# A change to a kernel

A Trainium2 kernel in raw Bass. Each change is traced through the code before it is run; then its result is given, and at the end why.

## The inputs

The reference program's inputs, by name, type and shape:

~~~text
x: float32 [32, 128, 512]
ctx_512: float32 [32, 128, 128]
g_xattn: float32 [1]
g_ffn: float32 [1]
L0_ffn_Wr: float32 [512, 7]
L0_ffn_br: float32 [7]
L0_ffn_gate_bias: float32 [7]
L0_ffn_Wup: float32 [7, 512, 512]
L0_ffn_bup: float32 [7, 512]
L0_ffn_Wgate: float32 [7, 512, 512]
L0_ffn_bgate: float32 [7, 512]
L0_ffn_Wdown: float32 [7, 512, 512]
L0_ffn_bdown: float32 [7, 512]
L0_ffn_Wsu: float32 [512, 512]
L0_ffn_bsu: float32 [512]
L0_ffn_Wsg: float32 [512, 512]
L0_ffn_bsg: float32 [512]
L0_ffn_Wsd: float32 [512, 512]
L0_ffn_bsd: float32 [512]
~~~

## The kernel

This version passes the check below. Parts that the changes do not touch are left out, as marked.

~~~python
import concourse.bass as bass
from concourse import mybir
from contextlib import ExitStack
import numpy as np
F32 = mybir.dt.float32
F16 = mybir.dt.float16
I32 = mybir.dt.int32
ALU = mybir.AluOpType
ACT = mybir.ActivationFunctionType
AX = mybir.AxisListType
P = 128
NB = 32
HID = 512
KT = HID // P
CTX = 128
NH = 32
NKV = 8
D = HID // NH
UNITS = 4
HPU = NH // UNITS
BLK = NH // 2
E_R = 7
E_ALL = 8
TT = 256
# ... lines 25 to 27 left out
STRIP = 2 * D
VW = STRIP
HPG = NH // NKV
# ... lines 31 to 35 left out
R_COLS = SLOT_TILES * TT // P
# ... lines 37 to 42 left out
def need(eng, sem, value):
    if isinstance(value, int) and value <= 0:
        return
    eng.wait_ge(sem, value)
def program(nc, a, out):
    ctx = ExitStack()
    phase = ExitStack()
    with ctx:
        def sb(name, shape, dt, where=ctx):
            return where.enter_context(nc.sbuf_tensor(name, shape, dt))
        def sem(name):
            return ctx.enter_context(nc.semaphore(name))
        wsc = nc.dram_tensor("wsc", (E_ALL * KT, 3, P, 2 * HID), F16, kind="Internal").ap()
        xnd = nc.dram_tensor("xnd", (NB * P, 2 * HID), F16, kind="Internal").ap()
        ysl = nc.dram_tensor("ysl", (SH_B0 * TT, HID), F32, kind="Internal").ap()
        X = sb("X", [P, NB, HID], F32)
        id16 = sb("id16", [P, P], F16)
        id32 = sb("id32", [P, P], F32)
        tri = sb("tri", [P, P], F16)
        one16 = sb("one16", [P, P], F16)
# ... lines 63 to 73 left out
        wrs = sb("wrs", [P, 2, KT, E_R], F16)
# ... lines 75 to 82 left out
        lane = sb("lane", [P, P], F16)
        slot_i = sb("slot_i", [P, 3, 2, NB], I32)
        slot_f = sb("slot_f", [P, 2, 2, NB], F32)
        ixr = sb("ixr", [P, 2, 2], I32)
        ixf = sb("ixf", [P, 4, 2], I32)
        msum = sb("msum", [P, NB, 8], F16)
        mx = sb("mx", [P, NB], F32)
        rev8 = sb("rev8", [P, 8], F32)
        sel = sb("sel", [P, 2, NB], F32)
        ex = sb("ex", [P, 2, NB], F32)
        e8 = sb("e8", [P, 6, 8], F32)
        i8 = sb("i8", [P, 2, 8], I32)
        it = sb("it", [P, SLOT_TILES], F32)
        ef = sb("ef", [P, 2, SLOT_TILES], F32)
        with ExitStack() as second:
            def sm(name, shape, dt):
                return sb(name, shape, dt, second)
            x2n = sm("x2n", [P, 4, HID], F32)
            xhl = sm("xhl", [P, 4, 2, HID], F16)
            xhT = sm("xhT", [P, 2, 2 * KT, P], F16)
            gate = sm("gate", [P, NB, 8], F32)
            bia = sm("bia", [P, NB, 8], F32)
            oh = sm("oh", [P, 2, NB, 8], F32)
            r1 = sm("r1", [P, NB, 8], F32)
            r2 = sm("r2", [P, NB, 8], F32)
            r3 = sm("r3", [P, NB, 8], F32)
            rnk = sm("rnk", [P, NB, 8], F32)
        with ExitStack() as third:
            row1h = sb("row1h", [P, 2, NB, P], F16, third)
            col1h = sb("col1h", [P, 2, NB, R_COLS], F16, third)
        yg = sb("yg", [P, 4, 2, HID], F32)
        ys = sb("ys", [P, 2, HID], F32)
        ob = sb("ob", [P, 4, HID], F32)
        def sa(name, shape, dt):
            return sb(name, shape, dt, phase)
        C = sa("C", [P, NB, NKV * D], F32)
        xn32 = sa("xn32", [P, 2, HID], F32)
        qx = sa("qx", [P, 2, HPG, NKV, 2, D], F16)
# ... lines 121 to 127 stand in the diff
        rec = sa("rec", [P, 2, NH // 2], F32)
        att = sa("att", [P, 2, HID], F32)
        wst = sa("wst", [P, 2, 3, HID], F32)
        whl = sa("whl", [P, 2, 3, 2, HID], F16)
        phase.close()
        wb = sb("wb", [P, 2, 3, KT, 2, HID], F16)
        bb = sb("bb", [P, 2, 2, KT], F32)
        bd = sb("bd", [P, 2, HID], F32)
        xs = sb("xs", [P, 2, 2, 2 * HID], F16)
        xT = sb("xT", [P, 2, 2, KT, TT], F16)
        u32 = sb("u32", [P, 2, KT, TT], F32)
        uhl = sb("uhl", [P, 2, KT, TT], F16)
        sl = sb("sl", [P, KT, TT], F32)
        g32 = sb("g32", [P, KT, TT], F32)
        ghl = sb("ghl", [P, 2, KT, TT], F16)
        yb = sb("yb", [P, 2, 2, HID], F32)
        PS = [ctx.enter_context(nc.psum_tensor(f"PS{i}", [P, 2, 512], F32)) for i in range(4)]
# ... lines 145 to 157 stand in the diff
        w_out = [sem(f"w_out{j}") for j in range(2)]
        x2_out = [sem(f"x2_out{j}") for j in range(4)]
        wl_in = [[sem(f"wl_in{l}{j}") for j in range(2)] for l in range(3)]
        bi_in = [sem(f"bi_in{j}") for j in range(2)]
        xs_in = [sem(f"xs_in{j}") for j in range(2)]
        xg_in = [sem(f"xg_in{j}") for j in range(2)]
        y_out = [sem(f"y_out{j}") for j in range(2)]
        scat = [sem(f"scat{j}") for j in range(2)]
        yg_in = [sem(f"yg_in{j}") for j in range(2)]
        ys_in = [sem(f"ys_in{j}") for j in range(2)]
        added = [sem(f"added{j}") for j in range(2)]
        o_out = [sem(f"o_out{j}") for j in range(2)]
        block = ctx.enter_context(nc.Block())
        Mb, Tb = PS[0], PS[1]
        Rb = PS[2]
        Ob = PS[3]
        Rb16 = [Rb[:, j, :].bitcast(F16).rearrange("p (n c) -> p n c", c=P) for j in range(2)]
        AT = Ob[:, 0, :]
        Obv = Ob[:, 1, :].rearrange("p (h c) -> p h c", c=VW)
# ... lines 177 to 182 stand in the diff
                body(b // 2, b % 2, b)
            with eng.Fori(0, (NB - 8) // 4) as i:
                for k in range(4):
                    body(2 * i + 2 + k // 2, k % 2, k)
            for b in range(NB - 4, NB):
                body(b // 2, b % 2, b % 4)
        def follow(half, par, quad, n):
            b = par + n
            if isinstance(half, int) and 2 * half + b >= NB:
                return None
            return half + b // 2, b % 2, (quad + n) % 4
        def number(half, par):
            return 2 * half + par
        def loads(half):
            if isinstance(half, int):
                return min(max(1, half - SH_A // 2 + 2), SLOT_TILES // 2 + 2)
            return half - SH_A // 2 + 2
        def tokens(half, shared=None):
            if shared is None:
                shared = not SH_A // 2 <= half < SH_B0 // 2
            if not shared:
                return xg_in, 32 * (half - SH_A // 2 + 1)
            late = isinstance(half, int) and half < SH_A // 2 or shared == "early"
            return xs_in, 32 * (half + 1 if late else half - SLOT_TILES // 2 + 1)
        def over_tiles(tile):
            first, second = SH_A // 2, SH_B0 // 2
            peeled = [0], [first - 1], [second - 1, second], [N_TILES // 2 - 1]
            loops = [(lambda h: 1, lambda h: tokens(h, "early")), (loads, lambda h: tokens(h, False)),
                     (lambda h: loads(N_TILES), lambda h: tokens(h, "late"))]
            for n, halves in enumerate(peeled):
                for half in halves:
                    for par in range(2):
                        tile(half, par, loads, tokens)
                if n < 3:
                    yield halves[-1] + 1, peeled[n + 1][0], *loops[n]
        @block.sync
        def _(sp):
            def load_w(b, par):
                sp.dma_start(wst[:, par, :, :], a["wall"][b]).then_inc(w_in[par], 16)
            xv = a["x"].rearrange("b p d -> p b d")
            n = NB // XC
            ctxv = a["ctx"].rearrange("b t d -> t b d")
            def load_rows(cs):
                for c in cs:
                    sp.dma_start(X[:, c * n:(c + 1) * n, :], xv[:, c * n:(c + 1) * n, :]).then_inc(x_in[c], 16)
            load_rows([0])
            sp.dma_start(C[:, 0:n, :], ctxv[:, 0:n, :]).then_inc(c_in[0], 16)
            load_w(0, 0)
            load_w(1, 1)
            sp.dma_start(gts[:, 0:1], a["g_xattn"].unsqueeze(0).to_broadcast([P, 1])).then_inc(S["const_in"], 16)
            sp.dma_start(gts[:, 1:2], a["g_ffn"].unsqueeze(0).to_broadcast([P, 1])).then_inc(S["const_in"], 16)
            sp.dma_start(brb[:, :], a["br"].unsqueeze(0).to_broadcast([P, E_R])).then_inc(S["const_in"], 16)
# ... lines 235 to 240 stand in the diff
                sp.dma_start(wsc[bass.ds(b, 1)].rearrange("o l p r -> (o p) l r"),
# ... lines 242 to 257 stand in the diff
            def other(i):
                return {"cond": sp.value_load(chg[0:1, bass.ds(i, 1)], min_val=0, max_val=1)}
            def load_layer(l, e, par, cond):
                sp.dma_start(wb[:, par, l, :, :, :].rearrange("p k h c -> p k (h c)"),
                             wsc.rearrange("(e k) l p r -> e l p k r", k=KT)[bass.ds(e, 1), l].rearrange("o p k r -> (o p) k r"), **cond).then_inc(wl_in[l][par], 16)
            def load_bias(e, par, cond):
                sp.dma_start(bb[:, par, :, :].rearrange("p l k -> p (l k)"),
                             a["bcol"][bass.ds(e, 1)].rearrange("o p r -> (o p) r"), **cond).then_inc(bi_in[par], 16)
                sp.dma_start(bd[:, par, :], a["bdown"][bass.ds(e, 1), :].to_broadcast([P, HID]), **cond).then_inc(bi_in[par], 16)
            def store_y(i, par):
                sp.wait_ge(S["y_ready"], 2 * i + 2)
                sp.dma_start(ysl[bass.ds(i * TT, TT), :].rearrange("(t p) c -> p t c", p=P), yb[:, par, :, :]).then_inc(y_out[par], 16)
            def load_x(i, par, b):
                need(sp, S["xt_done"], 2 * i - 2)
                for t in range(2):
                    sp.dma_start(xs[:, par, t, :], xnd[bass.ds((b + t) * P, P), :]).then_inc(xs_in[par], 16)
            always = {}
            def first_layer(l, par):
                load_layer(l, E_R, par, always)
                if l == 0:
                    load_bias(E_R, par, always)
            def store_x2(i):
                for r in range(4):
                    sp.wait_ge(S["x2l_ready"], 4 * i + r + 1)
                    sp.dma_start(xnd[bass.ds((4 * i + r) * P, P), :], xhl[:, r, :, :].rearrange("p h c -> p (h c)")).then_inc(x2_out[r], 16)
            store_x2(0)
            store_w(NB // 2 - 1, 1, True)
            store_x2(1)
            sp.wait_ge(S["x1_ready"], NB)
            for par in range(2):
                sp.wait_ge(w_out[par], 16 * (NB // 2))
            for l in range(3):
                first_layer(l, 0)
                store_x2(l + 2)
            with sp.Fori(5, NB // 4 - 1) as i:
                store_x2(i)
            for r in range(4):
# ... lines 295 to 306 left out
            def turn(i, par, cond2, cond3, xb=None):
                e2 = expert(i + 2)
                k2 = cond2(i + 2)
                if cond3 is not None:
# ... lines 311 to 314 left out
                if xb is not None:
                    load_x(i + 2, par, xb)
                if cond3 is not None:
# ... lines 318 to 334 left out
            def early_row(n, par):
                need(sp, S["shared_in"], 2 * n + par - 1)
# ... lines 337 to 367 left out
        def _(g):
            cp = [0]
            def link(ins):
                cp[0] += 1
                ins.then_inc(S["chainp"], 1)
# ... lines 373 to 376 left out
            link(g.memset(one16[:, :], 1.0))
# ... lines 378 to 380 left out
            g.tensor_copy(id16[:, :], id32[:, :]).then_inc(S["id_ready"], 1)
            g.affine_select(out=tri[:, :], in_=one16[:, :], compare_op=ALU.is_gt, fill=0.0, base=0,
# ... lines 383 to 394 left out
            def values(half, par, quad):
                b = 2 * half + par
                need(g, S["pv_done"], 2 * (b - 3))
                if not isinstance(half, int):
                    g.nop(nofuse=True)
                g.tensor_copy(Va[:, quad, :, 0:D], C[:, bass.ds(b, 1), :].rearrange("p o (h d) -> p (o h) d", d=D)).then_inc(S["va_ready"], 1)
            def rstd1(c):
# ... lines 402 to 406 left out
                link(g.tensor_tensor(ln[:, 3, bs], ln[:, 4, bs], mhalf[:, 0:1].to_broadcast([P, CHUNK]), ALU.pow))
# ... lines 408 to 413 left out
            def split_kq(half, par):
                b = 2 * half + par
                cv = C[:, bass.ds(b, 1), :].rearrange("p o (h d) -> p (o h) d", d=D)
                need(g, S["tk_done"], b - 1)
                g.wait_ge(S["kh_ready"], b + 1)
                if not isinstance(half, int):
# ... lines 420 to 423 left out
                xv = xn32[:, par, :].rearrange("p (k m d) -> p k m d", m=HPG, d=D)
                g.tensor_tensor(qx[:, par, :, :, 1, :].rearrange("p m k d -> p k m d"), xv,
                                qx[:, par, :, :, 0, :].rearrange("p m k d -> p k m d"), ALU.subtract).then_inc(S["q_split"], 1)
            def residual(half, par):
                b = 2 * half + par
                g.wait_ge(S["att_ready"], 2 * b + 2)
                xv = X[:, bass.ds(b, 1), :].rearrange("p o c -> p (o c)")
                g.tensor_tensor(xv, xv, att[:, par, :], ALU.add).then_inc(S["x1_ready"], 1)
# ... lines 432 to 442 left out
            def body(half, par, quad):
                start = isinstance(half, int) and number(half, par) == 0
                pv = (half - 1, 1) if par == 0 else (half, 0)
                after = follow(half, par, quad, 2)
                later = follow(half, par, quad, 3)
                if not start:
                    weights_lo(*pv)
                if after is not None:
                    values(*after)
                if later is not None:
                    split_kq(*later[:2])
                if isinstance(half, int) and number(half, par) < len(CHUNKS_IN):
                    for c in CHUNKS_IN[number(half, par)]:
                        rstd1(c)
                if not start:
                    residual(*pv)
                if isinstance(half, int) and number(half, par) == 1:
# ... lines 460 to 487 left out
            def fetch(n):
                for par in range(2):
                    if not isinstance(n, int):
# ... lines 491 to 504 left out
        def _(act):
            act.wait_ge(S["id_ready"], 1)
            act.wait_ge(S["ln1_ready"], 1)
            def high(half, par):
                b = 2 * half + par
                need(act, S["tk_done"], b - 1)
                cv = C[:, bass.ds(b, 1), :].rearrange("p o (h d) -> p (o h) d", d=D)
                act.activation(kx[:, par, 0, :, :, :], cv.unsqueeze(2).to_broadcast([P, NKV, 2, D]), ACT.Copy).then_inc(S["kh_ready"], 1)
                need(act, S["tq_done"], b - 1)
                act.activation(qx[:, par, :, :, 0, :].rearrange("p m k d -> p k m d"),
                               X[:, bass.ds(b, 1), :].rearrange("p o (k m d) -> p (o k) m d", m=HPG, d=D),
# ... lines 516 to 520 left out
            def exps(half, par, u):
                n = UNITS * (2 * half + par) + u
                need(act, S["pv_done"], 2 * (2 * half + par) + u // 2 - 1)
                act.wait_ge(S["t_done"], n + 1)
                act.activation(Pt[:, u, :, :].rearrange("p h s -> p (h s)"), Tb[:, :, :].rearrange("p o c -> p (o c)"), ACT.Exp,
                               scale=float(D) ** -0.5).then_inc(S["exp_done"], 1)
            def evac_o(half, par, hf):
                b = 2 * half + par
                act.wait_ge(S["pv_done"], 2 * b + hf + 1)
                need(act, S["otr_done"], 2 * b + hf - 1)
                act.activation(oT[:, hf, :], AT, ACT.Copy).then_inc(S["oT_ready"], 1)
            def weights_hi(half, par):
                b = 2 * half + par
                act.wait_ge(S["w64_ready"], b + 1)
                if not (isinstance(b, int) and b < 2):
# ... lines 536 to 548 left out
            def body(half, par, quad):
                after = follow(half, par, quad, 2)
                start = isinstance(half, int) and number(half, par) == 0
                later = follow(half, par, quad, 3)
                exps(half, par, 0)
                if isinstance(half, int) and number(half, par) == 1:
                    act.wait_ge(c_in[1], 16)
                if isinstance(half, int) and 2 * half + par + 3 < NB:
                    act.wait_ge(S["ln1_ready"], min(XC, (number(half, par) + 3) // CHUNK + 1))
                if later is not None:
                    high(*later[:2])
                exps(half, par, 1)
                if after is not None:
# ... lines 562 to 588 left out
            def evac_x(i, par):
                act.wait_ge(S["xt_done"], 2 * i + 1)
                need(act, S["l1_done"], 2 * i - 2)
                act.activation(xT[:, par, :, :, 0:P], PS[3][:, 0, :].bitcast(F16).rearrange("p (h k c) -> p h k c", h=2, k=KT),
                               ACT.Copy).then_inc(S["xTa_ready"], 1)
            def up_out(i, par, n_loads):
                for hf in range(2):
                    act.wait_ge(S["l1_done"], 2 * i + hf + 1)
                    if hf == 0:
                        act.wait_ge(bi_in[par], 32 * n_loads)
                        need(act, S["g_ready"], 2 * i - 2)
                    for m in range(2 * hf, 2 * hf + 2):
                        ins = act.activation(u32[:, par, m, :], PS[0][:, hf, bass.ds((m % 2) * TT, TT)], ACT.Identity,
                                             bias=bb[:, par, 0, m:m + 1], scale=1.0 / WS)
                    ins.then_inc(S["u_ready"], 1)
            def gate_out(i, par):
                for hf in range(2):
                    act.wait_ge(S["l2_done"], 2 * i + hf + 1)
                    need(act, S["g_ready"], 2 * i - 1 + hf)
                    for m in range(2 * hf, 2 * hf + 2):
                        ins = act.activation(sl[:, m, :], PS[1][:, hf, bass.ds((m % 2) * TT, TT)], ACT.Silu,
                                             bias=bb[:, par, 1, m:m + 1], scale=1.0 / WS)
                    ins.then_inc(S["s_ready"], 1)
# ... lines 612 to 615 left out
            def tile(half, par, loads_of, tokens_of):
                i = 2 * half + par
                last = isinstance(i, int) and i == N_TILES - 1
# ... lines 619 to 628 left out
        def _(v):
            cv = [0]
            def link(ins):
                cv[0] += 1
                ins.then_inc(S["chain"], 1)
                v.wait_ge(S["chain"], cv[0])
            n = NB // XC
            def stats1(c):
                v.wait_ge(x_in[c], 16)
                for b in range(c * n, (c + 1) * n):
                    ins = v.bn_stats(st1[:, b, :], X[:, b, :])
                link(ins)
                for b in range(c * n, (c + 1) * n):
                    ins = v.bn_aggr(mv1[:, b, :], st1[:, b, :])
                return ins
            def rstd(mv, t, bs):
                link(v.reciprocal(t[:, 3, bs], t[:, 2, bs]))
                link(v.tensor_scalar(t[:, 4, bs], mv[:, bs, 1], EPS, None, ALU.add))
                link(v.tensor_tensor(t[:, 4, bs], t[:, 4, bs], t[:, 3, bs], ALU.mult))
                link(v.tensor_tensor(t[:, 4, bs], t[:, 4, bs], t[:, 3, bs], ALU.mult))
                link(v.tensor_scalar(t[:, 4, bs], t[:, 4, bs], -0.5, 1.5, ALU.mult, ALU.add))
                link(v.tensor_tensor(t[:, 0, bs], t[:, 4, bs], t[:, 3, bs], ALU.mult))
                return v.scalar_tensor_tensor(out=t[:, 1, bs], in0=mv[:, bs, 0], scalar=-1.0, in1=t[:, 0, bs], op0=ALU.mult, op1=ALU.mult)
            def chunk1(c):
                stats1(c).then_inc(S["var1"], 1)
            chunk1(0)
            v.wait_ge(S["ln1_ready"], 1)
            def low_router():
                v.wait_ge(S["wrh_ready"], 1)
                v.tensor_tensor(wrs[:, 1, :, :], wr32[:, :, :], wrs[:, 0, :, :], ALU.subtract).then_inc(S["wrs_ready"], 1)
            def norm1(half, par):
                b = 2 * half + par
                need(v, S["q_split"], b - 1)
                v.tensor_scalar(xn32[:, par, :], X[:, bass.ds(b, 1), :].rearrange("p o c -> p (o c)"), ln[:, 0, bass.ds(b, 1)],
                                ln[:, 1, bass.ds(b, 1)], ALU.mult, ALU.add).then_inc(S["xn_ready"], 1)
            def evac_k(half, par, quad):
                b = 2 * half + par
                v.wait_ge(S["tk_done"], b + 1)
# ... lines 667 to 676 stand in the diff
                v.reciprocal(rec[:, hf, :], Obv[:, :, D]).then_inc(S["rec_done"], 1)
                v.wait_ge(S["rec_done"], 2 * b + hf + 1)
                need(v, S["x1_ready"], b - 1)
                v.scalar_tensor_tensor(out=att[:, par, hf * 256:(hf + 1) * 256].rearrange("p (h d) -> p h d", d=D), in0=Obv[:, :, 0:D],
                                       scalar=tg[:, 0:1], in1=rec[:, hf, :].unsqueeze(2).to_broadcast([P, NH // 2, D]),
                                       op0=ALU.mult, op1=ALU.mult).then_inc(S["att_ready"], 1)
            def stats2(half, par):
                b = 2 * half + par
                v.wait_ge(S["x1_ready"], b + 1)
                v.bn_stats(st2[:, bass.ds(b, 1), :].rearrange("p o c -> p (o c)"),
                           X[:, bass.ds(b, 1), :].rearrange("p o c -> p (o c)")).then_inc(S["st2_ready"], 1)
            def weights64(half, par):
                v.wait_ge(w_in[par], 16 * (half + 1))
                v.tensor_scalar(wst[:, par, :, :], wst[:, par, :, :], WS, None, ALU.mult).then_inc(S["w64_ready"], 1)
            norm1(0, 0)
            norm1(0, 1)
            v.wait_ge(S["wr_in"], 16)
            v.tensor_scalar(wr32[:, :, :], wr32[:, :, :], WS, None, ALU.mult).then_inc(S["wrs_ready"], 1)
            evac_k(0, 0, 0)
            evac_k(0, 1, 1)
            norm1(1, 0)
            maxes(0, 0, 0)
# ... lines 699 to 706 stand in the diff
                after = follow(half, par, quad, 2)
                pv = (half - 1, 1) if par == 0 else (half, 0)
                start = isinstance(half, int) and number(half, par) == 0
                later = follow(half, par, quad, 3)
                chunks = ()
                if isinstance(half, int) and number(half, par) < len(CHUNKS_IN):
                    chunks = CHUNKS_IN[number(half, par)]
                if isinstance(half, int) and later is not None:
                    v.wait_ge(S["ln1_ready"], min(XC, number(*later[:2]) // CHUNK + 1))
                if later is not None:
                    norm1(*later[:2])
                if nx is not None:
                    maxes(*nx[:2], 1)
                if not start:
                    normalise(*pv, 0)
                if after is not None:
                    evac_k(*after)
                if len(chunks) > 0:
                    chunk1(chunks[0])
                if nx is not None:
                    maxes(*nx[:2], 2)
# ... lines 728 to 743 stand in the diff
                for b in range(bs.start, bs.stop):
                    ins = v.bn_aggr(mv2[:, b, :], st2[:, b, :])
                ins.then_inc(S["var2"], 1)
                v.wait_ge(S["std2"], n)
                v.wait_ge(S["var2"], n)
                rstd(mv2, ln2, bs).then_inc(S["ln2_ready"], 1)
                v.wait_ge(S["ln2_ready"], n)
            normalise(NB // 2 - 1, 1, 0)
            stats2(NB // 2 - 1, 0)
            stats_to(1, slice(0, NB - 1))
            def norm2(b, k):
                need(v, S["x2l_ready"], b - 3)
                v.tensor_scalar(x2n[:, k, :], X[:, bass.ds(b, 1), :].rearrange("p o c -> p (o c)"), ln2[:, 0, bass.ds(b, 1)],
                                ln2[:, 1, bass.ds(b, 1)], ALU.mult, ALU.add).then_inc(S["x2n_ready"], 1)
            def evac_x2(b, k):
                v.wait_ge(S["t2_done"], b + 1)
                need(v, S["gate_done"], b - 1)
                v.tensor_copy(xhT[:, k % 2, :, :], Rb16[k % 2]).then_inc(S["x2T_ready"], 1)
            for b in range(3):
                norm2(b, b)
            normalise(NB // 2 - 1, 1, 1)
            stats2(NB // 2 - 1, 1)
            stats_to(2, slice(NB - 1, NB))
            v.wait_ge(S["whi_ready"], NB)
            v.wait_ge(S["wlo_ready"], NB - 1)
            v.tensor_tensor(whl[:, 1, :, 1, :], wst[:, 1, :, :], whl[:, 1, :, 0, :], ALU.subtract).then_inc(S["wlo_ready"], 1)
            def four(i, last):
                for k in range(4):
                    if not (last and k > 0):
                        norm2(4 * i + k + 3, (k + 3) % 4)
                    evac_x2(4 * i + k, k)
            four(0, False)
            with v.Fori(1, NB // 4 - 1) as i:
                four(i, False)
            four(NB // 4 - 1, True)
            def over_b(ap):
                return ap.unsqueeze(1).to_broadcast([P, NB, ap.shape[-1]])
            def over_e(ap):
                return ap.unsqueeze(2).to_broadcast([P, NB, 8])
# ... lines 783 to 790 left out
            def choose():
# ... lines 792 to 804 left out
                v.tensor_tensor(sel[:, :, :], sel[:, :, :], mx[:, :].unsqueeze(1).to_broadcast([P, 2, NB]), ALU.subtract).then_inc(S["rt_sel"], 1)
            def place():
# ... lines 807 to 814 left out
                while s < NB:
                    link(v.tensor_copy(dst[:, 0:s, :], src[:, 0:s, :]))
                    link(v.tensor_tensor(dst[:, s:NB, :], src[:, s:NB, :], src[:, 0:NB - s, :], ALU.add))
                    src, dst, s = dst, (r3 if dst is r2 else r2), 2 * s
# ... lines 819 to 841 left out
            def one_hots(bs):
                for k in range(2):
                    for b in bs:
                        v.tensor_scalar(row1h[:, k, b, :], lane[:, :], slot_f[:, 0, k, b:b + 1], None, ALU.is_equal)
                        ins = v.tensor_scalar(col1h[:, k, b, :], lane[:, 0:R_COLS], slot_f[:, 1, k, b:b + 1], tok[:, b:b + 1],
                                              ALU.is_equal, ALU.mult)
                ins.then_inc(S["hot_ready"], 1)
            def tables(ends):
# ... lines 850 to 853 left out
                link(v.tensor_tensor(prb[:, :, :], ex[:, :, :], mx[:, :].unsqueeze(1).to_broadcast([P, 2, NB]), ALU.mult))
# ... lines 855 to 865 left out
            def evac_x(i, par):
                v.wait_ge(S["xt_done"], 2 * i + 2)
                need(v, S["l1_done"], 2 * i - 2)
                v.tensor_copy(xT[:, par, :, :, P:TT], PS[3][:, 1, :].bitcast(F16).rearrange("p (h k c) -> p h k c", h=2, k=KT)).then_inc(S["xTv_ready"], 1)
            def split_u(i, par):
                for hf in range(2):
                    ms = slice(2 * hf, 2 * hf + 2)
                    v.wait_ge(S["u_ready"], 2 * i + hf + 1)
                    need(v, S["l2_done"], 2 * i)
# ... lines 875 to 877 left out
            def gating(i, par):
                for hf in range(2):
# ... lines 880 to 883 left out
                    need(v, S["l3_done"], 2 * i)
# ... lines 885 to 887 left out
            def down_out(i, par, stored):
                for t in range(2):
                    v.wait_ge(S["l3_done"], 2 * i + t + 1)
                    if t == 0:
                        need(v, y_out[par], 16 * stored)
# ... lines 893 to 897 left out
            def add_routed(n, par):
                for k in range(2):
                    for t in range(2):
# ... lines 901 to 908 left out
                        else:
                            v.wait_ge(S["cx"], 4 * n + 2 * par + t + 1)
                            if t == 0:
                                need(v, o_out[par], 16 * n)
# ... lines 913 to 919 left out
            def tile(half, par, stored, early=None, late=None, hots=None):
                i = 2 * half + par
                last = isinstance(i, int) and i == N_TILES - 1
                first = isinstance(i, int) and i == 0
# ... lines 924 to 928 left out
                if late is not None and not (isinstance(late, int) and late == 0):
# ... lines 930 to 932 left out
                if hots is not None:
                    one_hots(hots)
                if early is not None:
# ... lines 936 to 940 left out
                if late is not None:
                    for t in range(2):
                        v.wait_ge(S["y_ready"], 2 * i + t + 1)
                        add_shared(EARLY + 2 * late + t, yb[:, par, t, :])
                    add_routed(late, 0)
            for par in range(2):
                tile(0, par, 0)
            for j in range(4):
                v.wait_ge(x2_out[j], 16 * (NB // 4))
            for h in range(1, SH_A // 2 - 1):
                for par in range(2):
                    n = NB // HOT_TILES
                    c = 2 * (h - 1) + par
                    tile(h, par, h, hots=range(c * n, c * n + n))
            v.wait_ge(S["idT"], 1)
            v.tensor_scalar(idx[:, :], PS[2][:, 0, 0:R_COLS], float(MID), None, ALU.add).then_inc(S["idx_ready"], 1)
            for par in range(2):
                tile(SH_A // 2 - 1, par, SH_A // 2 - 1)
            with v.Fori(SH_A // 2, (SH_A + EARLY) // 2) as h:
                for par in range(2):
                    tile(h, par, h, early=2 * h + par - SH_A)
            with v.Fori((SH_A + EARLY) // 2, SH_B0 // 2) as h:
                for par in range(2):
                    tile(h, par, h)
            for par in range(2):
                tile(SH_B0 // 2, par, SH_B0 // 2, late=par)
            with v.Fori(SH_B0 // 2 + 1, N_TILES // 2 - 1) as h:
                for par in range(2):
                    tile(h, par, SH_B0 // 2, late=2 * h + par - SH_B0)
            for par in range(2):
                tile(N_TILES // 2 - 1, par, SH_B0 // 2, late=N_TILES - 2 + par - SH_B0)
            add_routed(NB // 4 - 1, 1)
        @block.tensor
        def _(pe):
            pe.wait_ge(S["id_ready"], 4)
            pe.wait_ge(S["vone"], 5)
            def tr_k(half, par):
# ... lines 978 to 983 stand in the diff
                ins.then_inc(S["tk_done"], 1)
            def tr_q(half, par):
                b = 2 * half + par
                pe.wait_ge(S["q_split"], b + 1)
                need(pe, S["qT_ready"], b)
                for g in range(2):
                    for m in range(HPG):
                        ins = pe.transpose(Rq[:, g, m, :], qx[:, par, m, 4 * g:4 * g + 4, :, :].rearrange("p k r d -> p (k r d)"), id16[:, :])
                ins.then_inc(S["tq_done"], 1)
            def strip(u, odd, rows):
                s = u % 2 * 2 + odd
                return slice(STRIP * s, STRIP * s + rows)
            def scores_max(half, par, quad, u):
                b = number(half, par)
                pe.wait_ge(S["kT_ready"], b + 1)
                pe.wait_ge(S["qT_ready"], b + 1)
                need(pe, S["max_done"], UNITS * b + u)
                for m in range(HPG):
                    for w, rows in ((0, STRIP), (1, D)):
                        for odd in range(2):
                            part = strip(u, odd, rows)
                            ins = pe.matmul(Mb[:, odd, m * P:(m + 1) * P], qT[part, quad, u // 2, m, :], kT[part, quad, w, u // 2, :],
                                            start=w == 0, stop=w == 1)
# ... lines 1007 to 1013 stand in the diff
                        part = strip(u, odd, rows)
# ... lines 1015 to 1024 stand in the diff
                pe.wait_ge(S["exp_done"], UNITS * b + 2 * hf + 2)
                pe.wait_ge(S["va_ready"], b + 1)
                need(pe, S["oT_ready"], 2 * b + hf)
                for c in range(4):
                    u, odd = 2 * hf + c // 2, c % 2
                    heads = Pt[:, u, odd * HPG:(odd + 1) * HPG, :].rearrange("p m s -> p (m s)")
                    ins = pe.matmul(AT[VW * c:VW * (c + 1), :], Va[:, quad, 4 * hf + c, :], heads, start=True, stop=True)
                ins.then_inc(S["pv_done"], 1)
            def tr_o(half, par, hf):
                b = 2 * half + par
                pe.wait_ge(S["oT_ready"], 2 * b + hf + 1)
                need(pe, S["att_ready"], 2 * b + hf)
# ... lines 1037 to 1047 stand in the diff
                after = follow(half, par, quad, 2)
                start = isinstance(half, int) and number(half, par) == 0
                pv = (*((half - 1, 1) if par == 0 else (half, 0)), (quad - 1) % 4)
                scores_T(half, par, quad, 0)
                if nx is not None:
                    scores_max(*nx, 1)
                if not start:
                    tr_o(*pv[:2], 0)
                if after is not None:
                    tr_k(*after[:2])
                scores_T(half, par, quad, 1)
                if nx is not None:
                    scores_max(*nx, 2)
                if after is not None:
                    tr_q(*after[:2])
                if not start:
                    outputs(*pv, 1)
# ... lines 1065 to 1075 stand in the diff
            outputs(NB // 2 - 1, 1, NB % 4 + 3, 1)
            tr_o(NB // 2 - 1, 1, 1)
            def tr_x2(b, k):
                pe.wait_ge(S["x2l_ready"], b + 1)
                need(pe, S["x2T_ready"], b - 1)
                for n in range(2 * KT):
                    ins = pe.transpose(Rb16[k % 2][:, n, :], xhl[:, k, n // KT, (n % KT) * P:(n % KT + 1) * P], id16[:, :])
                ins.then_inc(S["t2_done"], 1)
            def gates(b, k):
                pe.wait_ge(S["x2T_ready"], b + 1)
                terms = [(xh, wh, kt) for xh, wh in ((0, 0), (0, 1), (1, 0)) for kt in range(KT)]
                for n, (xh, wh, kt) in enumerate(terms):
                    ins = pe.matmul(PS[0][:, 0, bass.ds(b * 8, E_R)], xhT[:, k % 2, xh * KT + kt, :], wrs[:, wh, kt, :],
                                    start=(n == 0), stop=(n == len(terms) - 1))
# ... lines 1090 to 1095 stand in the diff
            def four(i, last):
                for k in range(4):
                    if not (last and k == 3):
                        tr_x2(4 * i + k + 1, (k + 1) % 4)
                    gates(4 * i + k, k)
            four(0, False)
            with pe.Fori(1, NB // 4 - 1) as i:
                four(i, False)
            four(NB // 4 - 1, True)
            pe.wait_ge(S["exp_done"], UNITS * NB)
            pe.wait_ge(S["att_ready"], 2 * NB)
            def ranks():
                pe.wait_ge(S["rt_mask"], 1)
                pe.wait_ge(S["x2T_ready"], NB)
                mv = msum[:, :, :].rearrange("p b e -> p (b e)")
                pe.matmul(PS[2][:, 0, 0:NB * 8], tri[:, :], mv, start=True, stop=True).then_inc(S["rt_cnt"], 1)
                pe.matmul(PS[2][:, 1, 0:NB * 8], one16[:, :], mv, start=True, stop=True).then_inc(S["rt_cnt"], 1)
            def tr_x(i, par, come):
                pe.wait_ge(come[0][par], come[1])
                for t in range(2):
                    need(pe, S["xTv_ready"] if t else S["xTa_ready"], i)
                    src = PS[3][:, t, :].bitcast(F16).rearrange("p (n c) -> p n c", c=P)
                    for n in range(2 * KT):
                        ins = pe.transpose(src[:, n, :], xs[:, par, t, n * P:(n + 1) * P], id16[:, :])
                    ins.then_inc(S["xt_done"], 1)
            TERMS = [(w, x, k) for w, x in ((0, 0), (0, 1), (1, 0)) for k in range(KT)]
            def feature_layer(l, bank, rhs, i, par, n_loads, free, done):
                pe.wait_ge(wl_in[l][par], 16 * n_loads)
                for hf in range(2):
                    need(pe, free, 2 * i - 1 + hf)
                    for m in range(2 * hf, 2 * hf + 2):
                        for n, (w, x, k) in enumerate(TERMS):
                            ins = pe.matmul(bank[:, hf, (m % 2) * TT:(m % 2 + 1) * TT], wb[:, par, l, k, w, m * P:(m + 1) * P],
                                            rhs(x, k), start=(n == 0), stop=(n == len(TERMS) - 1))
                    ins.then_inc(done, 1)
            def up(i, par, n_loads):
# ... lines 1132 to 1137 left out
            def down(i, par, n_loads):
                pe.wait_ge(wl_in[2][par], 16 * n_loads)
                pe.wait_ge(S["gl_ready"], 2 * i + 2)
                for t in range(2):
                    need(pe, S["y_ready"], 2 * i - 1 + t)
                    for n, (w, x, k) in enumerate(TERMS):
                        ins = pe.matmul(PS[2][:, t, :], ghl[:, x, k, t * P:(t + 1) * P], wb[:, par, 2, k, w, :],
                                        start=(n == 0), stop=(n == len(TERMS) - 1))
                    ins.then_inc(S["l3_done"], 1)
# ... lines 1147 to 1149 left out
            def tile(half, par, loads_of, tokens_of):
                i = 2 * half + par
                last = isinstance(i, int) and i == N_TILES - 1
                if isinstance(i, int) and i == SH_A - 2:
# ... lines 1154 to 1156 left out
                    for n, (k, b) in enumerate(pairs):
                        ins = pe.matmul(PS[2][:, 0, 0:R_COLS], row1h[:, k, b, :], col1h[:, k, b, :],
                                        start=(n == 0), stop=(n == len(pairs) - 1))
                    ins.then_inc(S["idT"], 1)
                if not last:
                    tr_x(i + 1, 1 - par, tokens_of(half + par))
                if isinstance(i, int) and i == 0:
# ... lines 1164 to 1167 left out
                if isinstance(i, int) and i == SH_A - 2:
                    pe.wait_ge(S["idx_ready"], 3)
                if isinstance(i, int) and i == 0:
# ... lines 1171 to 1201 left out
~~~

## The check

Each version is built for the chip and then run in the instruction-level simulator with its race detector on. The run must end, and the outputs must be finite and agree with the reference within bounds. A version can fail by a data race, a semaphore race, a deadlock, NaN or inf, wrong values, a read of memory that it has not written, or a refusal by the build. The simulator fills memory that was never written with NaN and refuses most reads of bytes that still belong to an earlier tile.

## Change 1, to the kernel above

~~~diff
--- before.py
+++ after.py
@@ -121,7 +121,9 @@
         kx = sa("kx", [P, 2, 2, NKV, 2, D], F16)
         qT = sa("qT", [P, 4, 2, HPG, P], F16)
         kT = sa("kT", [P, 4, 2, 2, P], F16)
-        negm = sa("negm", [P, 2, 2, BLK], F16)
+        negm = sa("negm", [P, 2, BLK], F16)
+        negT = sa("negT", [BLK, 2, P], F16)
+        negR = sa("negR", [P, 2, 2, HPG, P], F16)
         Pt = sa("Pt", [P, UNITS, HPU, P], F32)
         Va = sa("Va", [P, 4, NKV, VW], F32)
         oT = sa("oT", [P, 2, HID], F32)
@@ -145,13 +147,14 @@
         S = {}
         for n in ("const_in wr_in id_ready vone tanh_done var1 ln1_ready chain chainp "
                   "xn_ready kh_ready qh_ready k_split q_split tk_done tq_done kT_ready qT_ready "
-                  "va_ready oT_ready otr_done m_done max_done t_done exp_done pv_done att_ready x1_ready rec_done st2_ready "
+                  "va_ready oT_ready otr_done m_done max_done negx_done negT_ready t_done exp_done pv_done att_ready x1_ready rec_done st2_ready "
                   "w64_ready whi_ready wlo_ready "
                   "var2 std2 ln2_ready x2n_ready x2h_ready x2l_ready t2_done x2T_ready gate_done wrs_ready wrh_ready "
                   "rt_mask rt_cnt rt_sel rt_exp lg_read rnk_read hot_ready idT idx_ready phaseC "
                   "xt_done xTa_ready xTv_ready l1_done l2_done l3_done u_ready uh_ready ul_ready s_ready g_ready gh_ready gl_ready y_ready "
                   "ix_ready sct_ready cx shared_in").split():
             S[n] = sem(n)
+        neg_in = [sem(f"neg_in{j}") for j in range(2)]
         x_in = [sem(f"x_in{c}") for c in range(XC)]
         c_in = [sem(f"c_in{c}") for c in range(2)]
         w_in = [sem(f"w_in{j}") for j in range(2)]
@@ -177,6 +180,7 @@
         Obt = Ob[:, 1, :].rearrange("p (c h d) -> p c h d", c=4, h=4)
         Rk = Rb16[0][:, 0:4, :].rearrange("p (w g) c -> p w g c", w=2)
         Rq = Rb16[1].rearrange("p (g m) c -> p g m c", g=2)
+        NT = Rb16[0][0:BLK, 4, :]
         LG = PS[0][:, 0, 0:NB * 8].rearrange("p (b e) -> p b e", e=8)
         def over_batches(eng, body):
             for b in range(4):
@@ -235,6 +239,9 @@
             sp.dma_start(gbb[:, :], a["gbias"].unsqueeze(0).to_broadcast([P, E_R])).then_inc(S["const_in"], 16)
             sp.dma_start(wr32[:, :, :], a["wr"].rearrange("(k p) e -> p k e", p=P)).then_inc(S["wr_in"], 16)
             load_rows([1, 2, 3])
+            def neg_rows(half, par, pair):
+                sp.wait_ge(S["negT_ready"], 2 * number(half, par) + pair + 1)
+                sp.dma_start(negR[0::STRIP, par, pair, :, :], negT[:, pair, :]).then_inc(neg_in[pair], 16)
             def store_w(half, par, last):
                 b = number(half, par)
                 sp.wait_ge(S["wlo_ready"], b + 1)
@@ -242,16 +249,22 @@
                              whl[:, par, :, :, :].rearrange("p l h c -> p l (h c)")).then_inc(w_out[par], 16)
                 if not last:
                     load_w(b + 2, par)
+            neg_rows(0, 0, 0)
             load_rows([4, 5])
             sp.dma_start(C[:, n:NB, :], ctxv[:, n:NB, :]).then_inc(c_in[1], 16)
+            neg_rows(0, 0, 1)
             def body(half, par, quad):
                 nx = follow(half, par, quad, 1)
                 start = isinstance(half, int) and number(half, par) == 0
                 if start:
                     load_rows([6, 7])
+                if nx is not None:
+                    neg_rows(*nx[:2], 0)
                 if not start:
                     pv = (half - 1, 1) if par == 0 else (half, 0)
                     store_w(*pv, nx is None)
+                if nx is not None:
+                    neg_rows(*nx[:2], 1)
             over_batches(sp, body)
             def expert(i):
                 return sp.value_load(etab[0:1, bass.ds(i, 1)], min_val=0, max_val=E_ALL - 1)
@@ -667,10 +680,16 @@
                 v.tensor_copy(kT[:, quad, :, :, :], Rk).then_inc(S["kT_ready"], 1)
             def maxes(half, par, u):
                 b = number(half, par)
-                need(v, S["t_done"], UNITS * b + u - 7)
+                if u % 2 == 0:
+                    need(v, S["negx_done"], 2 * b - 1 + u // 2)
                 v.wait_ge(S["m_done"], UNITS * b + u + 1)
-                v.tensor_reduce(negm[:, par, u // 2, u % 2 * 8:u % 2 * 8 + 8], Mb[:, :, :].rearrange("p o (m t) -> p (o m) t", t=CTX),
+                v.tensor_reduce(negm[:, u // 2, u % 2 * 8:u % 2 * 8 + 8], Mb[:, :, :].rearrange("p o (m t) -> p (o m) t", t=CTX),
                                 AX.X, ALU.max, negate=True).then_inc(S["max_done"], 1)
+            def evac_neg(half, par, pair):
+                b = number(half, par)
+                v.wait_ge(S["negx_done"], 2 * b + pair + 1)
+                need(v, neg_in[pair], 16 * b)
+                v.tensor_copy(negT[:, pair, :], NT).then_inc(S["negT_ready"], 1)
             def normalise(half, par, hf):
                 b = 2 * half + par
                 v.wait_ge(S["otr_done"], 2 * b + hf + 1)
@@ -699,8 +718,10 @@
             chunk1(1)
             v.wait_ge(S["tanh_done"], 1)
             maxes(0, 0, 1)
+            evac_neg(0, 0, 0)
             maxes(0, 0, 2)
             maxes(0, 0, 3)
+            evac_neg(0, 0, 1)
             maxes(0, 1, 0)
             def body(half, par, quad):
                 nx = follow(half, par, quad, 1)
@@ -728,16 +749,19 @@
                 weights64(half, par)
                 if nx is not None:
                     maxes(*nx[:2], 3)
+                    evac_neg(*nx[:2], 0)
+                if not start:
+                    normalise(*pv, 1)
                 if len(chunks) > 1:
                     chunk1(chunks[1])
                 if isinstance(half, int) and number(half, par) == 1:
                     low_router()
-                if not start:
-                    normalise(*pv, 1)
                 if after is not None:
                     maxes(*after[:2], 0)
                 if not (isinstance(half, int) and number(half, par) < 2):
                     stats2(half - 1, par)
+                if nx is not None:
+                    evac_neg(*nx[:2], 1)
             over_batches(v, body)
             def stats_to(n, bs):
                 v.wait_ge(S["st2_ready"], bs.stop)
@@ -978,6 +1002,7 @@
                 b = 2 * half + par
                 pe.wait_ge(S["k_split"], b + 1)
                 need(pe, S["kT_ready"], b)
+                need(pe, S["negT_ready"], 2 * b - 2)
                 for w in range(2):
                     for g in range(2):
                         ins = pe.transpose(Rk[:, w, g, :], kx[:, par, w, 4 * g:4 * g + 4, :, :].rearrange("p k r d -> p (k r d)"), id16[:, :])
@@ -1007,7 +1032,7 @@
                 ins.then_inc(S["m_done"], 1)
             def scores_T(half, par, quad, u):
                 b = number(half, par)
-                pe.wait_ge(S["max_done"], UNITS * b + u + 1)
+                pe.wait_ge(neg_in[u // 2], 16 * (b + 1))
                 need(pe, S["exp_done"], UNITS * b + u)
                 for w, rows in ((0, STRIP), (1, D)):
                     for odd in range(2):
@@ -1015,10 +1040,9 @@
                         pe.matmul(Tb[:, odd, :], kT[part, quad, w, u // 2, :], qT[part, quad, u // 2, :, :].rearrange("p m c -> p (m c)"),
                                   start=w == 0, stop=False)
                 for odd in range(2):
-                    for m in range(HPG):
-                        h = (u % 2 * 2 + odd) * HPG + m
-                        ins = pe.matmul(Tb[:, odd, m * P:(m + 1) * P], negm[:, par, u // 2, h:h + 1].to_broadcast([P, P]), id16[:, :],
-                                        start=False, stop=m == HPG - 1)
+                    part = strip(u, odd, 1)
+                    ins = pe.matmul(Tb[:, odd, :], one16[part, :], negR[part, par, u // 2, :, :].rearrange("p m c -> p (m c)"),
+                                    start=False, stop=True)
                 ins.then_inc(S["t_done"], 1)
             def outputs(half, par, quad, hf):
                 b = 2 * half + par
@@ -1037,11 +1061,19 @@
                 for m in range(HPG):
                     ins = pe.transpose(Obt[:, :, m, :], oT[:, hf, m * P:(m + 1) * P], id32[:, :])
                 ins.then_inc(S["otr_done"], 1)
+            def tr_neg(half, par, pair):
+                b = number(half, par)
+                pe.wait_ge(S["max_done"], UNITS * b + 2 * pair + 2)
+                need(pe, S["negT_ready"], 2 * b + pair)
+                pe.wait_ge(S["kT_ready"], min(b + 2, NB) if isinstance(b, int) else b + 2)
+                pe.transpose(NT, negm[:, pair, :], id16[:, :]).then_inc(S["negx_done"], 1)
             for par in range(2):
                 tr_k(0, par)
                 tr_q(0, par)
             for u in range(4):
                 scores_max(0, 0, 0, u)
+                if u % 2 == 1:
+                    tr_neg(0, 0, u // 2)
             scores_max(0, 1, 1, 0)
             def body(half, par, quad):
                 nx = follow(half, par, quad, 1)
@@ -1065,11 +1097,14 @@
                 scores_T(half, par, quad, 2)
                 if nx is not None:
                     scores_max(*nx, 3)
+                    tr_neg(*nx[:2], 0)
                 if not start:
                     tr_o(*pv[:2], 1)
                 scores_T(half, par, quad, 3)
                 if after is not None:
                     scores_max(*after, 0)
+                if nx is not None:
+                    tr_neg(*nx[:2], 1)
                 outputs(half, par, quad, 0)
             over_batches(pe, body)
             tr_o(NB // 2 - 1, 1, 0)
@@ -1090,6 +1125,7 @@
                 ins.then_inc(S["gate_done"], 1)
             pe.wait_ge(S["kT_ready"], NB)
             pe.wait_ge(S["qT_ready"], NB)
+            pe.wait_ge(S["negT_ready"], 2 * NB)
             pe.wait_ge(S["wrs_ready"], 2)
             pe.wait_ge(S["max_done"], UNITS * NB)
             tr_x2(0, 0)
~~~

### Trace

**Step 1, the hunks.**
- `negm` loses its `par` axis and becomes [128,2,16] fp16. New are `negT` [16,2,128] and `negR` [128,2,2,4,128].
- Semaphores `negx_done`, `negT_ready` and `neg_in[0..1]` appear.
- `NT` is fp16 columns 512..639 of PS[2] bank 0, partitions 0..15.
- SP gains `neg_rows`: two calls in the prelude, two per body.
- DVE: `maxes` waits on `negx_done` instead of `t_done`, `evac_neg` is added, and `normalise(*pv, 1)` moves earlier.
- PE: `tr_k` waits on `negT_ready`. `scores_T` waits on `neg_in` and adds the maxima through a one-row matmul per bank. `tr_neg` is added, plus a closing `negT_ready` wait.

**Step 2, arithmetic.** Before, `negm` broadcast against `id16` gave Tb[t, m*128+c] += negm[c,h], with h = (u%2*2+odd)*4+m. Now `one16[part, :]` [1,128] against `negR[part, par, u // 2]` [1,512] adds negR[32s, m, c] to every t, with s = u%2*2+odd. The transpose puts h on partition h of `negT`. In the DMA, source row 4s+m lands at destination partition 32s, slot m. The values match, and fp16 passes through exactly.

**Step 3, matmul legality.** `strip(u, odd, 1)` starts at 0, 32, 64 or 96, the same partition for both operands. The output is 512 fp32, one bank. Do different row tiles meet in one bank? Bank `odd` gets only strip s within a unit, and the next unit waits `need(pe, S["exp_done"], UNITS * b + u)`. With `start=False` it adds to columns that the w==0 matmul set. `one16` is finished before the printed `id_ready` increment, and PE waits for 4.

**Step 4, DMA form.** The destination is [4,4,128] with dim 0 stepping 32 partitions; the source is [16,128]. Both have 2048 elements. The Trainium skill takes SBUF partitions from dim 0 only, and both patterns keep that. It picks k dividing both outer sizes, here 4, so unequal outer sizes are not barred. Whether the builder compares shapes rather than counts is not shown; this stays as a residual risk. No cast occurs.

**Step 5, transpose.** `negm[:, pair, :]` is [128,16], the output is [16,128] fp16, in an even run at byte 1024 of the bank. Narrow transposes do not accumulate and clear bits only. `Rk` lies in columns 0..511 and is also transpose output, so no sum is lost.

**Step 6, PS[2] bank 0, PE against DVE.** Can `tr_neg(b,·)` meet `evac_k`? It waits `kT_ready` b+2. For b=0 that is 2, after both prelude evacuations. In body 0, for b=1, it is 3, from `evac_k(2)`. For b=20 it is 22, and for b=31 `min` gives 32. So every issued `tr_k` has been read. Can `tr_k` meet `evac_neg`? Body b0 issues `tr_k(b0+2)` with `negT_ready` 2*b0+2, which is both evacuations of b0. `tr_neg(b,1)` waits 2b+1. `tr_x2` comes after 64. All pairs are ordered.

**Step 7, `negm` reuse without `par`.** `maxes(b,0)` waits `negx_done` 2b-1, which is `tr_neg(b-1,0)`. `maxes(b,2)` waits 2b, which is `tr_neg(b-1,1)`. Odd units write the other eight columns, later on the same queue. `tr_neg(b,pair)` waits `max_done` 4b+2*pair+2. The removed `t_done` wait protected matmul reads of `negm` that no longer exist.

**Step 8, `negT` and `negR`.** `evac_neg(b,pair)` waits `neg_in[pair]` 16b, so the previous DMA has landed before its source is overwritten. It also means that only one DMA per semaphore is in flight, so partial increments cannot mix. `negR[par]` for b was read by `scores_T(b-2)`. The DMA follows `negT_ready`, which follows `negx_done` from a PE transpose in body b-1, behind those matmuls. The skill says matmuls complete in program order. PE reads only after 16(b+1).

**Step 9, SP prelude.** Does `neg_rows(0,0,0)` block a load that its producer needs? `evac_neg(0,0,0)` follows `chunk1(1)` and `maxes(0,0,1)`; rows 1..3 and the first context part are already issued. `neg_rows(0,0,1)` needs only units 2 and 3. In body 0, `load_rows([6, 7])` precedes `neg_rows(1,·)`, so no chunk is missing.

**Step 10, cycles in body b0 (nx = b0+1).** PE `tr_neg(nx,0)` needs `maxes(nx,1)` and `evac_k(after)`; their PE inputs `scores_max(nx,1)`, `tr_o(pv,0)`, `tr_k(after)` come earlier. DVE `evac_neg(nx,0)` needs that transpose and `neg_in[0]` 16nx, from SP body b0-1. `tr_neg(nx,1)` needs `maxes(nx,3)` and `evac_neg(nx,0)`. Before `evac_neg(nx,1)` DVE runs `normalise(pv,1)`, for which PE already issued `tr_o(pv,1)`, and `maxes(after,0)`, whose `scores_max` precedes `tr_neg(nx,1)`. No wait points forward.

**Step 11, `store_w` between the two `neg_rows`.** It needs `wlo_ready` of b0-1, from `weights_lo(*pv)` at the start of the gpsimd body. The preceding gpsimd `residual(b0-2)` needs `normalise(b0-2,1)` in DVE body b0-1. `weights64(b0)` needs the load issued in SP body b0-1. No dependence on this body's second `neg_rows` is printed. The exact place of ACT `weights_hi` is left out.

**Step 12, moved `normalise`.** In body 1, `chunk1(chunks[1])` now follows `normalise(0,1)`. ACT body 1 waits `ln1_ready` 2, and gpsimd runs `values` and `split_kq` before `rstd1`. `need(v, S["x1_ready"], b - 1)` is not positive there. No cycle shows.

**Step 13, last trips.** At number 31 `nx` is None: no added calls. Each pair runs 32 times, so `negT_ready` reaches 64, as the closing wait asks.

**Step 14, space and aliasing.** Attention buffers grow from about 94.3 to 98.9 thousand bytes, below the 102.5 thousand of the expert set in the same place. Does the shift create overlap in time? `whl` now reaches `yb`, and `negR` lies under `wb` par 1. SP waits `x1_ready` 32 and all `w_out` before the first weight load, and expert writes follow from those loads. That covers both.

**Step 15, weighing.** No fault follows from the printed lines. The riskiest access is the transpose into the bank shared with `Rk`, closed by the `kT_ready` wait in `tr_neg` and the `negT_ready` wait in `tr_k`. Build treatment of the unequal DMA shapes and the omitted ACT ordering keep some doubt. The forecast is a pass.

Verdict before the run: it passes the check (chance of passing: 79 in 100).

### Result

The version passed the check.

## Why change 1 passed

A near version deadlocked:

~~~text
DeadlockException: Deadlock detected!
simulate(): machine quiescent with 7 timeline(s) still parked — deadlock:
  Core 0: DVE waits for PE, PE waits for DVE.
  The program has branches, so an instruction said to be still to come may never run.
  Core 0: DVE is stuck at I-3227 (EventSemaphore, just before kernel.py:692): negx_done (Sem123) is 3 and must be >= 4. PE I-5658 (Matmult, kernel.py:1069) would add 1, but comes 1 instruction after I-5657, where PE is stuck; 20 more instructions would add to it.
[cut]
~~~

From that version to this one:

~~~diff
--- before.py
+++ after.py
@@ -750,11 +750,11 @@
                 if nx is not None:
                     maxes(*nx[:2], 3)
+                    evac_neg(*nx[:2], 0)
+                if not start:
+                    normalise(*pv, 1)
                 if len(chunks) > 1:
                     chunk1(chunks[1])
                 if isinstance(half, int) and number(half, par) == 1:
                     low_router()
-                    evac_neg(*nx[:2], 0)
-                if not start:
-                    normalise(*pv, 1)
                 if after is not None:
                     maxes(*after[:2], 0)
~~~

`tr_neg` and `evac_neg` hand one small PSUM area, `NT`, back and forth, and this could break most easily. PE may transpose pair 1 only after `need(pe, S["negT_ready"], 2 * b + pair)`. DVE therefore has to evacuate pair 0 of the same batch before it waits for pair 1. Here `evac_neg(*nx[:2], 0)` stands directly under `if nx is not None:`, so every body with a next batch runs it, and `evac_neg(*nx[:2], 1)` comes later on the same queue.

The near version had that call under the test `number(half, par) == 1`, so body 0 skipped it. After the prelude `negT_ready` was 2. `tr_neg` for batch 1, pair 0, raised `negx_done` to 3. For pair 1, PE needs `negT_ready` 3, while DVE in `evac_neg` needs `negx_done` 2*1+1+1 = 4. The message prints exactly 3 against 4, with PE stuck one instruction before I-5658. It does not name PE's semaphore. By the printed counts it is `negT_ready`, because the other two waits of that `tr_neg`, `max_done` 8 and `kT_ready` 3, are already reached by DVE's earlier calls. The diff also moves `normalise(*pv, 1)`, which body 0 does not run, so that move has no part in this deadlock. The rule is the kernel's own: each wait needs an increment that is reachable without passing the opposite wait.

The trace in hindsight. The forecast was right. Step 10 decided it, with the counts of steps 6 to 8.

Step 14 is false in "about 94.3 to 98.9 thousand bytes": the printed buffers sum to 92,416 bytes before and 96,960 after. The 102,464 of the expert set and the reach into `yb`, which starts at byte 94,272, hold.

Step 9 is false in "needs only units 2 and 3": `neg_rows(0,0,1)` waits for `negT_ready` 2, and `tr_neg(0,0,1)` waits for `negT_ready` 1 and `kT_ready` 2, all reachable.

Step 12 rested on the left-out `CHUNKS_IN`, and step 11 on left-out ACT lines. The pass settles for the builder and simulator that the DMA from [16,128] to [4,4,128] is accepted and that no deadlock arises. A run on the chip: not run.

To carry over. When two engines pass one buffer back and forth by counted semaphores, check that each evacuation call sits at an indentation that runs it in every trip in which the other engine fills the buffer, the first included, and before the next wait on the other engine's count.
